# A change to a kernel

A Trainium2 kernel in raw Bass for eight cores. Each change is traced through the code before it is run; then its result is given, and at the end why.

## The kernel

This version passes the check below. Parts that the changes do not touch are left out, as marked.

~~~python
from contextlib import ExitStack
import concourse.bass as bass
from concourse import mybir
F32 = mybir.dt.float32
F16 = mybir.dt.float16
BF16 = mybir.dt.bfloat16
I32 = mybir.dt.int32
ALU = mybir.AluOpType
ACT = mybir.ActivationFunctionType
AX_X = mybir.AxisListType.X
P = 128
CORES = 8
QUADRANT = 32
LN_EPS = 1e-5
QBLOCK = 16
SCALE_FLOOR = 1e-12
MAGIC = 1.125 * 2.0 ** 22
NUDGE = 2.0 ** -22
X_LIFT, W_LIFT, H_LIFT = 2.0 ** 10, 2.0 ** 7, 2.0 ** -9
def chunks_of(count, size):
    return [(i, min(size, count - i)) for i in range(0, count, size)]
def live(n, count):
    return 0 <= n < count
class Programs:
    def __init__(self, span, sync, gpsimd, tensor, scalar, vector):
        self.span = span
        self.sync, self.gpsimd, self.tensor, self.scalar, self.vector = sync, gpsimd, tensor, scalar, vector
def broadcast(ap, shape):
    return ap.to_broadcast(list(shape))
class WeightQuantizer:
    GATE, UP, DOWN = range(3)
    def __init__(self, nc, ctx, ident, ident16, w_gate, w_up, w_down, gateT, upT, downT, downT_low, units, floors,
                 peak_bank, turn_banks):
        def sb(name, shape, dtype=F32):
            return ctx.enter_context(nc.sbuf_tensor(f"w_{name}", shape, dtype))
        def sem(name):
            return ctx.enter_context(nc.semaphore(f"w_{name}"))
# ... lines 38 to 66 left out
    def rows(self, j):
        t, k = self.jobs[j]
        return self.w[:, self.starts[j]:self.starts[j] + t * k]
    def blocks(self, tensor, j):
        t, k = self.jobs[j]
        start = self.starts[j] // QBLOCK
        return tensor[:, start:start + t * k // QBLOCK]
    def load_gate(self, sp):
        half, full = P // 2, self.full
        gate = self.rows(0).rearrange("p (m k) -> p m k", k=self.hidden)
        body = full * P
        sp.dma_start(gate[:, 0:full], self.w_gate[0:body].rearrange("(m p) k -> p m k", p=P)).then_inc(self.loaded[0], 16)
        sp.dma_start(gate[0:half, full], self.w_gate[body:self.inter]).then_inc(self.loaded[0], 16)
        sp.dma_start(gate[half:P, full], self.w_up[0:half]).then_inc(self.loaded[0], 16)
    def load_others(self, sp):
        sp.dma_start(self.rows(1).rearrange("p (m k) -> p m k", k=self.hidden),
                     self.w_up[P // 2:self.inter].rearrange("(m p) k -> p m k", p=P)).then_inc(self.loaded[1], 16)
        sp.dma_start(self.rows(2).rearrange("p (m k) -> p m k", k=self.inter),
                     self.w_down.rearrange("(m p) k -> p m k", p=P)).then_inc(self.loaded[2], 16)
    SCALE_STEPS = 3
# ... lines 87 to 100 left out
    def peaks_on_vector(self, dve):
        nc, half = self.nc, P // 2
        dve.wait_ge(self.scaled, self.SCALE_STEPS * 3)
        per_tile = self.hidden // QBLOCK
        middle = self.full * per_tile
        up_end = middle + (self.full + 1) * per_tile
        for column, part, first, end in ((self.GATE, slice(0, half), 0, middle + per_tile), (self.GATE, slice(half, P), 0, middle),
                                         (self.UP, slice(0, half), middle + per_tile, up_end), (self.UP, slice(half, P), middle, up_end),
                                         (self.DOWN, slice(0, P), up_end, self.scale.shape[1])):
            nc.vector.tensor_reduce(self.peaks[part, column:column + 1], self.scale[part, first:end], AX_X,
                                    ALU.max).then_inc(self.peaked, 1)
    PEAKED = 6
    def peaks_on_tensor(self, pe):
        pe.wait_ge(self.peaked, self.PEAKED)
        self.nc.tensor.transpose(self.peaks_ps, self.peaks[:], self.ident[:]).then_inc(self.peaks_turned, 1)
    def powers_on_vector(self, dve):
        nc = self.nc
        dve.wait_ge(self.peaks_turned, 1)
        nc.vector.tensor_reduce(self.peak[:], self.peaks_ps, AX_X, ALU.max).then_inc(self.peak_ready, 1)
        dve.wait_ge(self.peak_ready, 1)
        nc.vector.tensor_scalar(self.peak_bits[:], self.peak[:].bitcast(I32), 0x7F800000, None,
                                ALU.bitwise_and).then_inc(self.peak_ready, 1)
    def powers_on_tensor(self, pe):
        pe.wait_ge(self.peak_ready, 2)
        self.nc.tensor.matmul(self.unit_ps, broadcast(self.peak_bits[:].bitcast(F32), [3, P]), self.ident[0:3, 0:3],
                              start=True, stop=True).then_inc(self.unit_spread, 1)
    LIFTED = 12
    def lifts_on_vector(self, dve):
        nc, unit, inv_unit, units, products, ready = self.nc, self.unit, self.inv_unit, self.units, self.products, self.lift_ready
        IB, XB = self.inter // QBLOCK, self.hidden // QBLOCK
# ... lines 131 to 148 left out
    def multiply_on_pool(self, pool, j):
        t, k = self.jobs[j]
        blocks = t * k // QBLOCK
        pool.wait_ge(self.inverse_ready, j + 1)
        if j >= 2:
            pool.wait_ge(self.quantized, j - 1)
        self.nc.gpsimd.tensor_tensor(self.t[:, j % 2, 0:t * k].rearrange("p (b e) -> p b e", e=QBLOCK),
                                     self.rows(j).rearrange("p (b e) -> p b e", e=QBLOCK),
                                     broadcast(self.blocks(self.inverse, j).unsqueeze(2), [P, blocks, QBLOCK]),
                                     ALU.mult).then_inc(self.t_ready, 1)
    def magnitude_on_scalar(self, act, j):
        t, k = self.jobs[j]
        act.wait_ge(self.t_ready, j + 1)
        if j >= 1:
            act.wait_ge(self.quantized, j)
        self.nc.scalar.activation(self.magic[:, 0:t * k], self.t[:, j % 2, 0:t * k], ACT.Abs, scale=MAGIC).then_inc(self.magic_ready, 1)
# ... lines 165 to 190 left out
    def turn_rounds(self):
        rounds = []
        row_tiles = [(0, m) for m in range(self.full + 1)] + [(1, m) for m in range(self.full)]
        edge = self.inter
        for first, count in chunks_of(len(row_tiles), 4):
            for c in range(self.hidden // P):
                turns = [(self.rows(j)[:, m * self.hidden + c * P:m * self.hidden + (c + 1) * P], slice(i * P, (i + 1) * P))
                         for i, (j, m) in enumerate(row_tiles[first:first + count])]
                leaves = []
                for weight, dest, lo, hi in ((self.GATE, self.gateT, 0, edge), (self.UP, self.upT, edge, 2 * edge)):
                    begin, end = max(lo, first * P), min(hi, (first + count) * P)
                    if begin < end:
                        parts = [dest[:, o, c, begin - lo:end - lo] for o in range(2)]
                        leaves.append((weight, slice(begin - first * P, end - first * P), *parts))
                rounds.append((turns, max(j for j, _ in row_tiles[first:first + count]) + 1, leaves))
        D = self.hidden
        for first, count in chunks_of(self.downT.shape[1], 2):
            turns = []
            for c in range(first, first + count):
                at = (c - first) * D
                for i in range(D // P):
                    cols = slice(at + i * P, at + (i + 1) * P)
                    turns.append((self.down[:, i, c * P:(c + 1) * P], cols))
            rounds.append((turns, 3, [(self.DOWN, slice(0, count * D), self.downT[:, first:first + count],
                                       self.downT_low[:, first:first + count])]))
        return rounds
    def highs_through(self, r):
        return sum(len(leaves) for _, _, leaves in self.rounds[:r + 1])
    def lows_through(self, r):
        return self.highs_through(r)
    def bank(self, r):
        return self.turn_banks[:, r % self.turn_banks.shape[1]]
    def shaped(self, ap, like):
        return ap if len(like.shape) == 2 else ap.rearrange("p (a b) -> p a b", b=like.shape[2])
    def turn_on_tensor(self, pe, r):
        turns, jobs, _ = self.rounds[r]
        pe.wait_ge(self.quantized, jobs)
        before = r - self.turn_banks.shape[1]
        if before >= 0:
            pe.wait_ge(self.high_ready, self.highs_through(before))
            pe.wait_ge(self.low_ready, self.lows_through(before))
        for source, cols in turns:
            last = self.nc.tensor.transpose(self.bank(r)[:, cols], source, self.ident[:])
        last.then_inc(self.turned, 1)
    def high_on_scalar(self, act, r):
        act.wait_ge(self.turned, r + 1)
        act.wait_ge(self.lift_ready, self.LIFTED)
        for weight, cols, high, _ in self.rounds[r][2]:
            self.nc.scalar.activation(high, self.shaped(self.bank(r)[:, cols], high), ACT.Identity,
                                      scale=self.lift[:, weight:weight + 1]).then_inc(self.high_ready, 1)
    def low_on_vector(self, dve, r):
        leaves = self.rounds[r][2]
        dve.wait_ge(self.high_ready, self.highs_through(r))
        for weight, cols, high, low in leaves:
            self.nc.vector.scalar_tensor_tensor(low, self.shaped(self.bank(r)[:, cols], high), self.lift[:, weight:weight + 1], high,
                                                ALU.mult, ALU.subtract).then_inc(self.low_ready, 1)
def idle_products(nc, zeros, out, count):
    for _ in range(count):
        nc.tensor.matmul(out, zeros[:, 0:out.shape[0]], zeros[:], start=True, stop=True)
def gated_attention(nc, ctx, banks, zeros, ident, level_masks, load_ident, load_masks, load_state_space, later_loads, quantizer_of, x_in, x_res, Wq, bq, Wk, bk, Wv, bv, Wg, bg, Wo, bo, gamma, beta):
    batches, seq, D = x_in.shape
    S = Wq.shape[1]
    T = 4
    G = T * P
    groups = batches * seq // G
    per_batch = seq // G
    DC = D // P
    BASE = 32
    SMALL = 6
    HALVES = 2
    LEVELS = 8 * HALVES
    STEPS = 8 * HALVES
    assert S == P and per_batch == 2
    def sb(name, shape):
        return ctx.enter_context(nc.sbuf_tensor(name, shape, F32))
    def sem(name):
        return ctx.enter_context(nc.semaphore(name))
    w_qkg = sb("w_qkg", [P, 3, DC, S])
    w_v = sb("w_v", [P, DC, S])
    w_o = sb("w_o", [P, D])
    b_qkg = sb("b_qkg", [P, 3])
    bv_all = sb("bv_all", [P, S])
    bo_all = sb("bo_all", [P, D])
    gamma_all = sb("gamma_all", [P, D])
    beta_all = sb("beta_all", [P, D])
    minus_half, eps = sb("minus_half", [P, T]), sb("eps", [P, T])
    bn, ybn = sb("bn", [P, T, 6]), sb("ybn", [P, T, 6])
    x_mv = sb("x_mv", [P, 2, T, 2])
    x_rstd = sb("x_rstd", [P, 2, T])
    x_shift = sb("x_shift", [P, 2, T])
    minus_one = sb("minus_one", [P, T])
    y_mv = sb("y_mv", [P, T, 2])
    y_rstd, y_shift = sb("y_rstd", [P, T]), sb("y_shift", [P, T])
    norm = sb("norm", [P, T, D])
    residual = sb("residual", [P, 2, T, D])
    normT = sb("normT", [P, DC, G])
    qk = sb("qk", [P, 2, 2, G])
    g = sb("g", [P, 2, G])
    total = sb("total", [P, G])
    v = sb("v", [P, 2, T, S])
    masked = sb("masked", [P, SMALL, T, BASE])
    diagonal = sb("diagonal", [P, T, BASE])
    scoresT = sb("scoresT", [P, T, P])
    keys = sb("keys", [P, T, S])
    state = sb("state", [P, 2 * T, S])
    outT = keys[:].rearrange("p t s -> p (t s)")
    y = sb("y", [P, T, D])
    small_ps = banks[:, 0:2].rearrange("p b c -> p (b c)")
    off_ps = banks[:, 2].rearrange("p (t c) -> p t c", t=T)
    y_ps, proj_ps = banks[:, 3:5], banks[:, 5:8]
    keys_ps = out_ps = y_ps[:, 0, :]
    update_ps = y_ps[:, 1, :]
    idle_keys_ps, idle_update_ps = keys_ps[:, 0:2 * P], update_ps[:, 0:2 * P]
    zeros_ready = sem("zeros_ready")
    ident_in, masks_in, weights_in, biases_in, bo_in, beta_in, output_in, later_in = (
        sem("ident_in"), sem("masks_in"), sem("a_weights_in"), sem("a_biases_in"), sem("bo_in"), sem("beta_in"),
        sem("a_output_in"), sem("later_in"))
    x_loaded = [sem(f"x_loaded{i}") for i in range(2)]
    constants = sem("a_constants")
    bn_ready, x_stats, x_rstd_ready, norm_ready = sem("bn_ready"), sem("x_stats"), sem("x_rstd_ready"), sem("norm_ready")
    x_eps_ready, y_eps_ready = sem("x_eps_ready"), sem("y_eps_ready")
    x_shift_ready = sem("x_shift_ready")
    normT_done, normT_ready = sem("normT_done"), sem("normT_ready")
    q_done, k_done, g_done, v_done = sem("q_done"), sem("k_done"), sem("g_done"), sem("v_done")
    q_ready, k_ready, g_ready, v_ready = sem("q_ready"), sem("k_ready"), sem("g_ready"), sem("v_ready")
    level_done, decay_ready = sem("level_done"), sem("decay_ready")
    masked_ready, diagonal_ready = sem("masked_ready"), sem("diagonal_ready")
    off_ready, scores_ready = sem("off_ready"), sem("scores_ready")
    keys_done, keys_ready, update_done, state_ready = sem("keys_done"), sem("keys_ready"), sem("update_done"), sem("state_ready")
    out_done, outT_ready, y_done, y_ready = sem("out_done"), sem("outT_ready"), sem("y_done"), sem("y_ready")
    ybn_ready, y_stats, y_rstd_ready, z_ready = sem("ybn_ready"), sem("y_stats"), sem("y_rstd_ready"), sem("z_ready")
    y_shift_ready, scaled_ready = sem("y_shift_ready"), sem("scaled_ready")
    beta_ready, bo_ready, x1_ready = sem("beta_ready"), sem("bo_ready"), sem("x1_ready")
    x_view = x_in.rearrange("b (h t p) d -> (b h) p t d", t=T, p=P)
    tot = [g]
    at = 0
    for i in range(1, 8):
        n = G >> i
        tot.append(total[:, at:at + n])
        at += n
    quantizer = quantizer_of(ctx, update_ps, proj_ps)
    PLACES = 4
    ALL = (0, 1, 2)
    turn_places = [(groups, place) for place in range(PLACES)]
    rounds = len(quantizer.rounds)
    MULTIPLY_STEP, MAGNITUDE_STEP, ROUND_STEP = [0, 1, 3], [1, 2, 3], [1, 2, 3]
    BETA_STEP = [1, 2, 4, 4]
    MIDDLE = 4
    def rounds_at(k, place):
        if (k, place) not in turn_places:
            return ()
        i = turn_places.index((k, place))
        return range(i * rounds // len(turn_places), (i + 1) * rounds // len(turn_places))
    START_IDLE = 56
    LEVEL_IDLE = {(0, 1, 0): 16, (0, 5, 0): 20, (0, 7, 1): 4, (1, 7, 1): 4, (2, 7, 1): 4,
                  (3, 5, 0): 10, (3, 6, 1): 10, (3, 7, 1): 6}
    KEYS_IDLE, TURNED_IDLE, SCORES_IDLE, OUT_IDLE = [3, 3, 3, 12], 4, [4, 4, 4, 1], [0, 0, 0, 14]
    span = (-1, groups + 2)
    WEIGHTS, BIASES, OUTPUT = 16 * 4, 16 * 4, 16 * 2
    def tile(n, t):
        return x_res[:, bass.ds(n * T + t, 1), :].rearrange("p o d -> p (o d)")
    def sync(sp):
        def load(n, i):
            sp.dma_start(x_res[:, bass.ds(n * T, T), :], x_view[bass.ds(n, 1)].rearrange("o p t d -> p (o t) d")
                         ).then_inc(x_loaded[i], 16)
        load(0, 0)
        load_ident(sp, ident_in)
        for i, w in enumerate((Wq, Wk, Wg)):
            sp.dma_start(w_qkg[:, i], w.rearrange("(c p) s -> p c s", p=P)).then_inc(weights_in, 16)
        sp.dma_start(w_v[:], Wv.rearrange("(c p) s -> p c s", p=P)).then_inc(weights_in, 16)
        for i, b in enumerate((bq, bk, bg)):
            sp.dma_start(b_qkg[:, i:i + 1], b.rearrange("(p o) -> p o", o=1)).then_inc(biases_in, 16)
        sp.dma_start(bv_all[:], bv.partition_broadcast(P)).then_inc(biases_in, 16)
        sp.dma_start(bo_all[:], bo.partition_broadcast(P)).then_inc(bo_in, 16)
        load(1, 1)
        quantizer.load_gate(sp)
        load_masks(sp, masks_in)
        sp.dma_start(beta_all[:], beta.partition_broadcast(P)).then_inc(beta_in, 16)
        quantizer.load_others(sp)
        sp.dma_start(w_o[:], Wo).then_inc(output_in, 16)
        sp.dma_start(gamma_all[:], gamma.partition_broadcast(P)).then_inc(output_in, 16)
        for pair in range(1, groups // 2):
            for i in range(2):
                sp.wait_ge(x_loaded[i], pair * 16)
                load(pair * 2 + i, i)
        load_state_space(sp, later_in)
    def gpsimd(pool):
        nc.gpsimd.memset(zeros[:], 0.0).then_inc(zeros_ready, 1)
        nc.gpsimd.memset(minus_half[:], -0.5).then_inc(constants, 1)
        nc.gpsimd.memset(eps[:], LN_EPS).then_inc(constants, 1)
        nc.gpsimd.memset(minus_one[:], -1.0).then_inc(constants, 1)
        nc.gpsimd.memset(scoresT[:], 0.0).then_inc(constants, 1)
        pool.wait_ge(constants, 4)
        def add_bo(n, p):
            if n == 0:
                pool.wait_ge(bo_in, 16)
            pool.wait_ge(norm_ready, n + 1)
            if n >= 2:
                pool.wait_ge(y_ready, n - 1)
            nc.gpsimd.tensor_tensor(residual[:, p], norm[:], broadcast(bo_all[:].unsqueeze(1), [P, T, D]),
                                    ALU.add).then_inc(bo_ready, 1)
        def add_beta(n):
            if n == 0:
                pool.wait_ge(beta_in, 16)
            pool.wait_ge(norm_ready, n + 1)
            xn = x_res[:, bass.ds(n * T, T), :]
            nc.gpsimd.tensor_tensor(xn, xn, broadcast(beta_all[:].unsqueeze(1), [P, T, D]),
                                    ALU.add).then_inc(beta_ready, 1)
        def step(k, p, parts=ALL):
            if k == 0:
                add_bo(k, p)
            if live(k - 1, groups):
                pool.wait_ge(decay_ready, STEPS * (k - 1) + HALVES * MIDDLE)
                if k in BETA_STEP:
                    add_beta(BETA_STEP.index(k))
                elif k in MULTIPLY_STEP:
                    quantizer.multiply_on_pool(pool, MULTIPLY_STEP.index(k))
            if 1 in parts and live(k - 2, groups):
                n = k - 2
                pool.wait_ge(y_stats, n + 1)
                if n >= 1:
                    pool.wait_ge(z_ready, n)
                nc.gpsimd.tensor_tensor(y_rstd[:], y_mv[:, :, 1], eps[:], ALU.add).then_inc(y_eps_ready, 1)
                nc.gpsimd.tensor_tensor(y_shift[:], y_mv[:, :, 0], minus_one[:], ALU.mult).then_inc(y_eps_ready, 1)
                pool.wait_ge(y_eps_ready, 2 * n + 2)
                nc.gpsimd.tensor_tensor(y_rstd[:], y_rstd[:], minus_half[:], ALU.pow).then_inc(y_rstd_ready, 1)
                pool.wait_ge(y_rstd_ready, n + 1)
                nc.gpsimd.tensor_tensor(y_shift[:], y_shift[:], y_rstd[:], ALU.mult).then_inc(y_shift_ready, 1)
            if live(k + 1, groups):
                pool.wait_ge(x_stats, k + 2)
                if k >= 1:
                    pool.wait_ge(norm_ready, k)
                rstd = x_rstd[:, 1 - p]
                shift = x_shift[:, 1 - p]
                nc.gpsimd.tensor_tensor(rstd, x_mv[:, 1 - p, :, 1], eps[:], ALU.add).then_inc(x_eps_ready, 1)
                nc.gpsimd.tensor_tensor(shift, x_mv[:, 1 - p, :, 0], minus_one[:], ALU.mult).then_inc(x_eps_ready, 1)
                pool.wait_ge(x_eps_ready, 2 * k + 4)
                nc.gpsimd.tensor_tensor(rstd, rstd, minus_half[:], ALU.pow).then_inc(x_rstd_ready, 1)
                pool.wait_ge(x_rstd_ready, k + 2)
                nc.gpsimd.tensor_tensor(shift, shift, rstd, ALU.mult).then_inc(x_shift_ready, 1)
            if live(k - 1, groups):
                pool.wait_ge(decay_ready, STEPS * k)
            if k >= 1 and live(k, groups):
                add_bo(k, p)
            if k in MULTIPLY_STEP[:2]:
                quantizer.multiply_on_pool(pool, MULTIPLY_STEP.index(k))
            if 2 in parts and live(k - 2, groups):
                if k == 2:
                    pool.wait_ge(output_in, OUTPUT)
                pool.wait_ge(z_ready, k - 1)
                nc.gpsimd.tensor_tensor(y[:], y[:], broadcast(gamma_all[:].unsqueeze(1), [P, T, D]),
                                        ALU.mult).then_inc(scaled_ready, 1)
            if k == groups:
                add_beta(groups - 1)
        return step
    def tensor(pe):
        def level(n, p, i, half):
            if (n, i, half) in LEVEL_IDLE:
                if n >= 1:
                    pe.wait_ge(y_ready, n)
                idle_products(nc, zeros, idle_keys_ps, LEVEL_IDLE[n, i, half])
            if i == 0:
                if half == 0:
                    pe.wait_ge(q_ready, n + 1)
                    pe.wait_ge(k_ready, n + 1)
                    if n >= 1:
                        pe.wait_ge(masked_ready, n)
            else:
                pe.wait_ge(decay_ready, STEPS * n + HALVES * (i - 1) + half + 1)
            if i == SMALL and half == 0 and n >= 1:
                pe.wait_ge(off_ready, n)
            qn, kn = qk[:, p, 0], qk[:, p, 1]
            for c in range(half * T // HALVES, (half + 1) * T // HALVES):
                if i < SMALL:
                    for b in range(P // BASE):
                        t0 = c * P + b * BASE
                        last = nc.tensor.matmul(
                            small_ps[b * BASE:(b + 1) * BASE, (i * T + c) * BASE:(i * T + c + 1) * BASE],
                            kn[:, t0:t0 + BASE], qn[:, t0:t0 + BASE], start=True, stop=True)
                else:
                    m = 1 << (i - 1)
                    for b in range(P // (2 * m)):
                        j0, t0 = 2 * m * b, 2 * m * b + m
                        last = nc.tensor.matmul(off_ps[j0:j0 + m, c, t0:t0 + m],
                                                kn[:, c * P + j0:c * P + j0 + m],
                                                qn[:, c * P + t0:c * P + t0 + m], start=True, stop=True)
            last.then_inc(level_done, 1)
        def y_product(n):
            if n == 0:
                pe.wait_ge(output_in, OUTPUT)
                pe.wait_ge(quantizer.lift_ready, 1)
            pe.wait_ge(state_ready, T * n + T)
            idle_products(nc, zeros, idle_update_ps, OUT_IDLE[n])
            pe.wait_ge(outT_ready, n + 1)
            for t in range(T):
                last = nc.tensor.matmul(y_ps[:, t // 2, (t % 2) * D:(t % 2 + 1) * D],
                                        outT[:, t * P:(t + 1) * P], w_o[:], start=True, stop=True)
            last.then_inc(y_done, 1)
        def transposes(n, p, c):
            if c == 0:
                pe.wait_ge(norm_ready, n + 1)
            if n >= 1:
                pe.wait_ge(k_ready if c == 0 else g_ready, n)
            for t in range(T):
                last = nc.tensor.transpose(proj_ps[:, c, t * P:(t + 1) * P],
                                           norm[:, t, c * P:(c + 1) * P], ident[:])
            last.then_inc(normT_done, 1)
        def project(which, bank, c, done):
            last = nc.tensor.matmul(proj_ps[:, bank, :], w_qkg[:, which, c], normT[:, c],
                                    start=c == 0, stop=c == DC - 1)
            if c == DC - 1:
                last.then_inc(done, 1)
        def v_product(tiles, n, final):
            for t in tiles:
                for c in range(DC):
                    last = nc.tensor.matmul(proj_ps[:, 2, t * S:(t + 1) * S], normT[:, c, t * P:(t + 1) * P],
                                            w_v[:, c], start=c == 0, stop=c == DC - 1)
            if final:
                last.then_inc(v_done, 1)
        def turn(k, place):
            for i in rounds_at(k, place):
                if i == 0:
                    pe.wait_ge(k_ready, groups)
                    pe.wait_ge(g_ready, groups)
                    pe.wait_ge(v_ready, groups)
                quantizer.turn_on_tensor(pe, i)
        def step(k, p, parts=ALL):
            a, b = live(k, groups), live(k - 1, groups)
            n, r = k - 1, 1 - p
            if k == 0:
                pe.wait_ge(zeros_ready, 1)
                idle_products(nc, zeros, idle_keys_ps, START_IDLE)
                pe.wait_ge(ident_in, 16)
            if b:
# ... lines 525 to 557 left out
            if b:
                if n >= 1:
                    pe.wait_ge(y_ready, n)
                idle_products(nc, zeros, idle_keys_ps, KEYS_IDLE[n])
                pe.wait_ge(decay_ready, STEPS * n + STEPS)
                if n >= 1:
# ... lines 564 to 567 left out
            if b:
                idle_products(nc, zeros, idle_update_ps, TURNED_IDLE)
                pe.wait_ge(keys_ready, n + 1)
                for c in range(T):
# ... lines 572 to 574 left out
            if b:
                idle_products(nc, zeros, idle_keys_ps, SCORES_IDLE[n])
                pe.wait_ge(scores_ready, n + 1)
                for c in range(T):
# ... lines 579 to 593 left out
        def high_parts(k, place):
            for i in rounds_at(k, place):
                quantizer.high_on_scalar(act, i)
# ... lines 597 to 686 left out
            def decays(i):
                if b:
                    decay(n, r, i, 0)
                    decay(n, r, i, 1)
            def low_parts(place):
                for i in rounds_at(k, place):
                    quantizer.low_on_vector(dve, i)
            def round_part(part):
                if k in ROUND_STEP:
                    quantizer.round_on_vector(dve, ROUND_STEP.index(k), part)
                low_parts(part)
# ... lines 698 to 780 left out
            if b:
                dve.wait_ge(update_done, n + 1)
                dve.wait_ge(decay_ready, STEPS * n + STEPS)
                for t in range(T):
                    update = update_ps[:, t * S:(t + 1) * S]
                    leaving = state[:, (r * T + t + 1) % (2 * T)]
                    if n >= 1 or t:
                        dve.wait_ge(state_ready, T * n + t)
                    if r == 0 and t == 0:
                        last = nc.vector.tensor_copy(leaving, update)
                    else:
                        last = nc.vector.scalar_tensor_tensor(leaving, state[:, r * T + t], tot[7][:, t:t + 1], update,
                                                              ALU.mult, ALU.add)
                    last.then_inc(state_ready, 1)
            if k == 1:
                quantizer.powers_on_vector(dve)
        return step
    programs = Programs(span, sync, gpsimd, tensor, scalar, vector)
    programs.ALL, programs.groups, programs.group_tiles, programs.quantizer = ALL, groups, T, quantizer
    programs.later_in, programs.later_loads = later_in, later_loads
    programs.x1_ready, programs.y_ready = x1_ready, y_ready
    programs.masked_ready, programs.off_ready = masked_ready, off_ready
    return programs
class StateSpaceWeights:
    KINDS = 3
    def __init__(self, nc, ctx, conv_w, Win, A_log, Wout):
        def sb(what, shape):
            return ctx.enter_context(nc.sbuf_tensor(f"s_{what}", shape, F32))
        D, self.taps = conv_w.shape[0], conv_w.shape[2]
        self.N = A_log.shape[0]
        self.DC = D // P
        self.E = (Win.shape[1] - self.N) // 2 // self.N
        self.rows = (self.KINDS - 1) * QUADRANT + self.N
        assert self.E == 2
        self.w_in, self.w_mean = sb("w_in", [P, self.DC, Win.shape[1]]), sb("w_mean", [P, self.DC, self.rows])
        self.tap, self.conv_b = sb("tap", [P, self.DC, self.taps]), sb("conv_b", [P, self.DC])
        self.b_pair, self.b_mean = sb("b_pair", [self.N, self.KINDS, self.E]), sb("b_mean", [self.N, self.KINDS])
        self.a_log = sb("a_log", [self.N, 1])
        self.w_out = sb("w_out", [self.N + 1, D])
        self.loads = 6 + self.DC + self.E
    def load(self, sp, loaded, conv_w, conv_b, Win, b_in, Wout, b_out, A_log):
        N, E = self.N, self.E
        sp.dma_start(self.w_in[:], Win.rearrange("(c p) n -> p c n", p=P)).then_inc(loaded, 16)
        sp.dma_start(self.tap[:], conv_w.rearrange("(c p) o k -> p c (o k)", p=P)).then_inc(loaded, 16)
        for c in range(self.DC):
            sp.dma_start(self.conv_b[:, c:c + 1], conv_b[c * P:(c + 1) * P].rearrange("(p o) -> p o", o=1)).then_inc(loaded, 16)
        for i in range(E):
            sp.dma_start(self.b_pair[:, 0, i:i + 1], b_in[0:N].rearrange("(n o) -> n o", o=1)).then_inc(loaded, 16)
        sp.dma_start(self.b_pair[:, 1:], b_in[N:].rearrange("(k n e) -> n k e", n=N, e=E)).then_inc(loaded, 16)
        sp.dma_start(self.a_log[:], A_log.rearrange("(n o) -> n o", o=1)).then_inc(loaded, 16)
        sp.dma_start(self.w_out[0:N], Wout).then_inc(loaded, 16)
        sp.dma_start(self.w_out[N:N + 1], b_out.rearrange("(o d) -> o d", o=1)).then_inc(loaded, 16)
def feed_forwards_and_state_space(nc, ctx, banks, zeros, before, ident, ident16, x_res, gateT, upT, downT, downT_low, units, floors, ssm, seq, out_view):
    tiles, D = x_res.shape[1], x_res.shape[2]
    inter = gateT.shape[3]
    DC = D // P
    half = inter // 2
    XB, HB = D // QBLOCK, inter // QBLOCK
    B = HB + XB
    W = inter + D
    HC = 2 * inter // P
    HT_FIRST = 8
    whole = inter // P
    rest = inter - whole * P
    assert 2 * rest == P
    BANK = banks.shape[2]
    edge = inter - BANK
    H_BEHIND, Y_BEHIND = 3, 6
    STORE = 2
    GAP = 3
    turns = 2 * tiles + GAP
    N, TAPS, rows = ssm.N, ssm.taps, ssm.rows
    LEFT = (TAPS - 1) // 2
    RIGHT = TAPS - 1 - LEFT
    per_seq = seq // P
    sequences = tiles // per_seq
    HALF = seq // 2
    per_half = HALF // P
    FLAT = 1e-4
    DELTA, B_ROWS, C_ROWS = (slice(kind * QUADRANT, kind * QUADRANT + N) for kind in range(3))
    last_tile = [s * per_seq + (per_half if h == 0 else per_seq - 1) for s in range(sequences) for h in range(2)]
    START = [tile + Y_BEHIND + 2 + later for tile, later in zip(last_tile, (0, 1, 0, 1))]
    PROJECT_STEP = START
    TAP_STEP = [step - 1 for step in PROJECT_STEP]
    LOG_STEP = [step + 1 for step in PROJECT_STEP]
    SOFT_STEP = [step + 1 for step in LOG_STEP]
    SCAN_STEP = [step + 1 for step in SOFT_STEP]
    PAIRS = per_half // 2
    PAIR_STEP = [step + 1 + i for step in SCAN_STEP for i in range(PAIRS)]
    def sb(what, shape, dtype=F32):
        return ctx.enter_context(nc.sbuf_tensor(f"f_{what}", shape, dtype))
    def sem(what):
        return ctx.enter_context(nc.semaphore(f"f_{what}"))
    row_sum, mean, squares = sb("row_sum", [P, 2]), sb("mean", [P, 2]), sb("squares", [P, 2])
    rstd, shift, unused = sb("rstd", [P, 2]), sb("shift", [P, 2]), sb("unused", [P, 2, D])
    root = sb("root", [P, 2])
    minus_half, eps = units[:, 3:4], units[:, 4:5]
    t_all, magic, total = sb("t", [P, 2, W]), sb("magic", [P, W]), sb("total", [P, W])
    on_grid = sb("on_grid", [P, W], F16)
    scale, inverse = sb("scale", [P, 2, B]), sb("inverse", [P, B])
    high, low = sb("high", [P, 2, B, 2], BF16), sb("low", [P, 2, B, 2], F16)
    parts = sb("parts", [P, 2, 2, W], F16)
    xT = sb("xT", [P, 2, 2 * DC, P], F16)
    hT_two = (sb("hT", [P, HC, P], F16),
              before.quantizer.magic[:, 0:HC * P // 2].bitcast(F16).rearrange("p (c t) -> p c t", t=P))
    silu = sb("silu", [P, 2, inter])
    both_ps = banks[:, 0:3].rearrange("p b c -> p (b c)")
    gate_ps, up_ps = both_ps[:, 0:inter], both_ps[:, 3 * BANK - inter:3 * BANK]
    hT_ps = banks[:, 7].bitcast(F16).rearrange("p (c t) -> p c t", t=P)
    y_ps = banks[:, 6, 0:D]
    xT_s_ps = banks[:, 5]
    xT_ps = xT_s_ps[:, 0:DC * P].bitcast(F16).rearrange("p (c t) -> p c t", t=P)
    s_T_ps = xT_s_ps[:, DC * P:2 * DC * P].rearrange("p (c t) -> p c t", t=P)
    s_bn, s_mv, s_rstd = sb("s_bn", [P, 6]), sb("s_mv", [P, 2, 2]), sb("s_rstd", [P, 2])
    s_shift = sb("s_shift", [P, 2])
    s_eps, s_minus_one = sb("s_eps", [P, 1]), sb("s_minus_one", [P, 1])
    s_norm = sb("s_norm", [P, 2, D])
    s_normT = sb("s_normT", [P, sequences, DC, LEFT + seq + RIGHT])
    s_conv = sb("s_conv", [P, 2, DC, HALF])
    soft, decay, taylor, b_bar = (before.quantizer.w[0:N, i * HALF:(i + 1) * HALF] for i in range(4))
    state = before.quantizer.w[0:N, 4 * HALF:6 * HALF].rearrange("n (h l) -> n h l", h=2)
    gated = sb("gated", [N + 1, HALF])
    a, flat, a_neg, a_inv, a_flat, not_flat = (sb(w, [N, 1]) for w in ("a", "flat", "a_neg", "a_inv", "a_flat", "not_flat"))
    square_scale, square_bias, flat_rest = sb("square_scale", [N, 1]), sb("square_bias", [N, 1]), sb("flat_rest", [N, 1])
    b_neg, decay_bias = sb("b_neg", [N, 1]), sb("decay_bias", [N, 1])
    idle_ps = banks[3 * QUADRANT:, 3, 0:2 * P]
    s_ps, pair_ps = banks[0:rows, 3], banks[:, 4].rearrange("p (t d) -> p t d", t=2)
    sum_ready, mean_ready, squares_ready, var_ready, root_ready, shift_ready, norm_ready = (
        sem("sum_ready"), sem("mean_ready"), sem("squares_ready"), sem("var_ready"), sem("root_ready"),
        sem("shift_ready"), sem("norm_ready"))
    peaks, scale_ready, inverse_ready = sem("peaks"), sem("scale_ready"), sem("inverse_ready")
    high_ready, split_ready = sem("high_ready"), sem("split_ready")
    t_ready, magic_ready, summed, rounded, parts_ready = (
        sem("t_ready"), sem("magic_ready"), sem("summed"), sem("rounded"), sem("parts_ready"))
    xT_done, xT_ready = sem("xT_done"), sem("xT_ready")
    gate_done, up_done, silu_ready, h_ready = sem("gate_done"), sem("up_done"), sem("silu_ready"), sem("h_ready")
    hT_done, hT_ready, y_done, y_added = sem("hT_done"), sem("hT_ready"), sem("y_done"), sem("y_added")
    stored = sem("stored")
    s_cleared, s_w_step, s_w_ready, s_a_ready, s_a_step, s_bias_step = (
        sem("s_cleared"), sem("s_w_step"), sem("s_w_ready"), sem("s_a_ready"), sem("s_a_step"),
        sem("s_bias_step"))
    s_bn_ready, s_stats, s_eps_ready, s_rstd_ready, s_shift_ready, s_norm_ready = (
        sem("s_bn_ready"), sem("s_stats"), sem("s_eps_ready"), sem("s_rstd_ready"), sem("s_shift_ready"), sem("s_norm_ready"))
    s_T_done, s_normT_ready, tap_ready, conv_step = (
        sem("s_T_done"), sem("s_normT_ready"), sem("tap_ready"), sem("conv_step"))
    projected, evacuated, exp_ready, log_ready, soft_ready, decay_ready, taylor_ready = (
        sem("projected"), sem("evacuated"), sem("exp_ready"), sem("log_ready"), sem("soft_ready"),
        sem("decay_ready"), sem("taylor_ready"))
    scan_step, gated_ready, pair_done, pair_added = (
        sem("scan_step"), sem("gated_ready"), sem("pair_done"), sem("pair_added"))
    PARTS_IDLE = {3: 8, 18: 12}
    GATE_IDLE = {1: 18, 2: 7, 10: 6, 12: 12, 13: 9, 14: 10, 19: 4, 20: 34, 21: 26, 22: 4, 24: 9, 25: 12}
    NORM_IDLE = {16: 12, 17: 5, 18: 2}
    FIRST_H_IDLE = {16: 3, 17: 3, 18: 10, 35: 7, 36: 7, 37: 7}
    LAST_H_IDLE = {16: 5, 17: 5, 18: 3, 35: 3, 36: 4, 37: 3}
    span = (-3, turns + Y_BEHIND - 1)
    CLEARED = 7
    W_STEPS, A_STEPS, BIAS_STEPS = 5, 11, 3
    FOLDS = (TAPS - 1) * DC
    SCAN_STEPS = 4
    def live(n):
        return 0 <= n < tiles or tiles + GAP <= n < turns
    def through(n):
        return max(0, min(n + 1, tiles)) + max(0, min(n + 1, turns) - tiles - GAP)
    def slot_live(k):
        return live(k) or live(k - H_BEHIND)
    def slots_through(k):
        return sum(slot_live(i) for i in range(k + 1))
    def wait_some(eng, semaphore, count):
        if count > 0:
            eng.wait_ge(semaphore, count)
    def tile_of(n):
        return n if n < tiles else n - tiles - GAP
    def x_tile(i):
        return x_res[:, i, :]
    def tile(n):
        return x_tile(tile_of(n))
    def slot_blocks(slot):
        return slice(0 if live(slot - H_BEHIND) else HB, B if live(slot) else HB)
    def slot_cols(slot):
        return slice(0 if live(slot - H_BEHIND) else inter, W if live(slot) else inter)
    def by_block(ap):
        return ap.rearrange("p (b e) -> p b e", e=QBLOCK)
    def by_pair(ap):
        return ap.rearrange("p (b f e) -> p b f e", f=QBLOCK // 2, e=2)
    def head_tile(k, behind):
        i = k - Y_BEHIND - behind
        return i if 0 <= i < tiles else None
    def heads_before(k):
        return max(0, min(k - Y_BEHIND - 1, tiles))
    def half_cols(u):
        return HALF - (u % 2)
    def sync(sp):
        for j in range(tiles // STORE):
            sp.wait_ge(y_added, tiles + j * STORE + STORE)
            sp.dma_start(out_view[j], x_res[:, j * STORE:(j + 1) * STORE, :]).then_inc(stored, 16)
        sp.wait_ge(stored, 16 * (tiles // STORE))
    def gpsimd(pool):
        nc.gpsimd.memset(s_eps[:], LN_EPS).then_inc(s_cleared, 1)
        nc.gpsimd.memset(s_minus_one[:], -1.0).then_inc(s_cleared, 1)
        nc.gpsimd.memset(s_normT[:, :, :, 0:LEFT], 0.0).then_inc(s_cleared, 1)
        nc.gpsimd.memset(s_normT[:, :, :, LEFT + seq:], 0.0).then_inc(s_cleared, 1)
        nc.gpsimd.memset(s_conv[:, 1, :, HALF - 1:], 0.0).then_inc(s_cleared, 1)
        nc.gpsimd.memset(gated[:], 1.0).then_inc(s_cleared, 1)
        nc.gpsimd.memset(ssm.w_mean[:], 0.0).then_inc(s_cleared, 1)
        pool.wait_ge(s_cleared, CLEARED)
        def feed_forward(k):
            p = k % 2
            if slot_live(k):
                blocks, t = slot_blocks(k), by_block(t_all[:, p, slot_cols(k)])
                count = blocks.stop - blocks.start
                pool.wait_ge(inverse_ready, slots_through(k))
                nc.gpsimd.tensor_tensor(t, t, broadcast(inverse[:, blocks].unsqueeze(2), [P, count, QBLOCK]),
                                        ALU.mult).then_inc(t_ready, 1)
                pool.wait_ge(high_ready, slots_through(k))
                nc.gpsimd.tensor_tensor(low[:, p, blocks], broadcast(scale[:, p, blocks].unsqueeze(2), [P, count, 2]),
                                        high[:, p, blocks], ALU.subtract).then_inc(split_ready, 1)
            n = k + 2
            if live(n):
                pool.wait_ge(var_ready, through(n))
                here = slice(p, p + 1)
                nc.gpsimd.tensor_tensor(root[:, here], root[:, here], minus_half, ALU.pow).then_inc(root_ready, 1)
                pool.wait_ge(root_ready, through(n))
                wait_some(pool, norm_ready, through(n - 2))
                nc.gpsimd.tensor_tensor(rstd[:, here], root[:, here], s_minus_one[:], ALU.mult)
                nc.gpsimd.tensor_tensor(shift[:, here], mean[:, here], root[:, here], ALU.mult).then_inc(shift_ready, 1)
        def state_space_head(k):
            i = head_tile(k, 0)
            if i is not None:
                pool.wait_ge(s_stats, i + 1)
                wait_some(pool, s_norm_ready, i - 1)
                r, shift_of_s = s_rstd[:, i % 2:i % 2 + 1], s_shift[:, i % 2:i % 2 + 1]
                nc.gpsimd.tensor_tensor(r, s_mv[:, i % 2, 1:2], s_eps[:], ALU.add).then_inc(s_eps_ready, 1)
                pool.wait_ge(s_eps_ready, i + 1)
                nc.gpsimd.tensor_tensor(r, r, minus_half, ALU.pow).then_inc(s_rstd_ready, 1)
                pool.wait_ge(s_rstd_ready, i + 1)
                nc.gpsimd.tensor_scalar(shift_of_s, s_mv[:, i % 2, 0:1], r, -1.0, ALU.mult, ALU.mult).then_inc(s_shift_ready, 1)
        def step(k):
            if k == span[0]:
                pool.wait_ge(before.quantizer.lift_ready, before.quantizer.LIFTED)
            state_space_head(k)
            feed_forward(k)
        return step
    def tensor(pe):
        def transpose_h(n, first, last_chunk):
            sides = parts[:, (n + H_BEHIND) % 2]
            for c in range(first, min(last_chunk, 2 * whole)):
                o, at = c // whole, c % whole * P
                last = nc.tensor.transpose(hT_ps[:, c - first], sides[:, o, at:at + P], ident16[:])
            if last_chunk == HC:
                for o in range(2):
                    last = nc.tensor.transpose(hT_ps[o * rest:(o + 1) * rest, HC - 1 - first], sides[:, o, whole * P:inter],
                                               ident16[:])
            last.then_inc(hT_done, 1)
        def transpose_x(n):
            sides = parts[:, n % 2]
            for c in range(2 * DC):
                first = inter + c % DC * P
                last = nc.tensor.transpose(xT_ps[:, c], sides[:, c // DC, first:first + P], ident16[:])
            last.then_inc(xT_done, 1)
        def project(n, w, out, first, end):
            passes = [(c, 0, c % DC) for c in range(2 * DC)] + [(c, 1, c) for c in range(DC)]
            for j, (c, side, wc) in enumerate(passes):
                last = nc.tensor.matmul(out[:, first:end], xT[:, n % 2, c], w[:, side, wc, first:end],
                                        start=j == 0, stop=j == len(passes) - 1)
            return last
        def feed_forward(k):
            x, h = k - 2, k - 5
            if x == 0:
                pe.wait_ge(before.masked_ready, before.groups)
                pe.wait_ge(before.off_ready, before.groups)
                pe.wait_ge(before.quantizer.high_ready, before.quantizer.highs_through(before.quantizer.last))
                pe.wait_ge(before.quantizer.low_ready, before.quantizer.lows_through(before.quantizer.last))
            idle_products(nc, zeros, idle_ps, PARTS_IDLE.get(x, 0))
            if slot_live(x):
                pe.wait_ge(parts_ready, slots_through(x))
            if live(x):
                wait_some(pe, xT_ready, through(x - 1))
                wait_some(pe, s_normT_ready, heads_before(k))
                transpose_x(x)
            if live(h):
                wait_some(pe, hT_ready, 2 * through(h - 1))
                transpose_h(h, 0, HT_FIRST)
            if live(x):
                if x == 1:
                    pe.wait_ge(before.y_ready, before.groups)
                idle_products(nc, zeros, idle_ps, GATE_IDLE.get(x, 0))
                pe.wait_ge(xT_ready, through(x))
                wait_some(pe, silu_ready, through(x - 1))
                project(x, gateT, gate_ps, 0, BANK)
                wait_some(pe, h_ready, through(x - 1))
                state_space_transpose(k)
                project(x, gateT, gate_ps, BANK, inter)
                project(x, upT, up_ps, 0, edge).then_inc(gate_done, 1)
            else:
                idle_products(nc, zeros, idle_ps, NORM_IDLE.get(x, 0))
                state_space_transpose(k)
            if live(h):
                idle_products(nc, zeros, idle_ps, FIRST_H_IDLE.get(x, 0))
                pe.wait_ge(hT_ready, 2 * through(h) - 1)
                transpose_h(h, HT_FIRST, HC)
            if live(x):
# ... lines 1083 to 1097 left out
        def state_space_pair(k):
            if k in PAIR_STEP:
                j = PAIR_STEP.index(k)
                pe.wait_ge(gated_ready, j // PAIRS + 1)
                wait_some(pe, pair_added, j)
                for t in range(2):
                    first = ((j % PAIRS) * 2 + t) * P
                    last = nc.tensor.matmul(pair_ps[:, t], gated[:, first:first + P], ssm.w_out[:],
                                            start=True, stop=True)
                last.then_inc(pair_done, 1)
        def state_space_transpose(k):
            i = head_tile(k, 1)
            if i is not None:
                pe.wait_ge(s_norm_ready, i + 1)
                wait_some(pe, s_normT_ready, i)
                wait_some(pe, xT_ready, through(k - 2))
                for c in range(DC):
                    last = nc.tensor.transpose(s_T_ps[:, c], s_norm[:, i % 2, c * P:(c + 1) * P], ident[:])
                last.then_inc(s_T_done, 1)
# ... lines 1117 to 1128 left out
        def step(k):
            feed_forward(k)
# ... lines 1131 to 1195 left out
        def row_sums(n):
            if live(n):
                if n < tiles:
                    act.wait_ge(before.x1_ready, n // before.group_tiles + 1)
                else:
                    act.wait_ge(pair_added, tile_of(n) // 2 + 1)
                wait_some(act, mean_ready, through(n - 2))
                wait_some(act, sum_ready, through(n - 1))
                nc.scalar.activation(unused[:, 0], tile(n), ACT.Identity,
                                     accum_out=row_sum[:, n % 2:n % 2 + 1]).then_inc(sum_ready, 1)
        def state_space_normalize(k):
            i = head_tile(k, 0)
            if i is not None:
                act.wait_ge(s_shift_ready, i + 1)
                wait_some(act, s_T_done, i - 1)
                nc.scalar.activation(s_norm[:, i % 2], x_tile(i), ACT.Identity, scale=s_rstd[:, i % 2:i % 2 + 1],
                                     bias=s_shift[:, i % 2:i % 2 + 1]).then_inc(s_norm_ready, 1)
        def state_space_projections(k):
            if k in LOG_STEP:
                u = LOG_STEP.index(k)
                act.wait_ge(projected, u + 1)
                wait_some(act, soft_ready, u)
                wait_some(act, taylor_ready, u)
                nc.scalar.activation(soft, s_ps[DELTA], ACT.Abs, bias=ssm.b_mean[:, 0:1]).then_inc(evacuated, 1)
        def state_space_logarithms(k):
            if k in LOG_STEP:
                u = LOG_STEP.index(k)
                nc.scalar.preload_act_table_set("natural_log_exp_and_others")
                act.wait_ge(evacuated, u + 1)
                nc.scalar.activation(soft, soft, ACT.Exp, scale=-1.0).then_inc(exp_ready, 1)
                act.wait_ge(exp_ready, u + 1)
                nc.scalar.activation(soft, soft, ACT.Ln, bias=1.0).then_inc(log_ready, 1)
        def state_space_decays(k):
            if k in SOFT_STEP:
                u = SOFT_STEP.index(k)
                act.wait_ge(soft_ready, u + 1)
                act.wait_ge(s_a_step, A_STEPS)
                act.wait_ge(s_bias_step, BIAS_STEPS)
                wait_some(act, gated_ready, u)
                nc.scalar.activation(decay, soft, ACT.Exp, scale=a_neg[:], bias=decay_bias[:]).then_inc(decay_ready, 1)
                nc.scalar.activation(taylor, soft, ACT.Square, scale=square_scale[:], bias=square_bias[:]).then_inc(taylor_ready, 1)
        def first_tap(k):
            if k in TAP_STEP:
                u = TAP_STEP.index(k)
                s, h, cols = u // 2, u % 2, half_cols(u)
                act.wait_ge(s_normT_ready, last_tile[u] + 1)
                wait_some(act, projected, u - 1)
                for c in range(DC):
                    nc.scalar.activation(s_conv[:, h, c, 0:cols], s_normT[:, s, c, h * HALF:h * HALF + cols], ACT.Identity,
                                         scale=ssm.tap[:, c, 0:1], bias=ssm.conv_b[:, c:c + 1]).then_inc(tap_ready, 1)
        def state_space_evict(k):
            i = head_tile(k, 1)
            if i is not None:
                if i == 0:
                    act.wait_ge(s_cleared, CLEARED)
                act.wait_ge(s_T_done, i + 1)
                s, first = i // per_seq, LEFT + (i % per_seq) * P
                nc.scalar.activation(s_normT[:, s, :, first:first + P], s_T_ps, ACT.Identity).then_inc(s_normT_ready, 1)
        def step(k):
            if k == span[0]:
                act.wait_ge(before.later_in, before.later_loads)
                nc.scalar.activation(a[:], ssm.a_log[:], ACT.Exp).then_inc(s_a_ready, 1)
            feed_forward(k)
            state_space_normalize(k)
            first_tap(k)
# ... lines 1261 to 1388 left out
        def scale_inputs(k):
            if k in SOFT_STEP:
                u = SOFT_STEP.index(k)
                dve.wait_ge(decay_ready, u + 1)
                nc.vector.tensor_scalar(b_bar, decay, 1.0, a_inv[:], ALU.subtract, ALU.mult).then_inc(scan_step, 1)
# ... lines 1394 to 1410 left out
        def step(k):
            feed_forward(k)
            if k == 0:
                coefficients()
            if k == 1:
                weights()
            scale_inputs(k)
        return step
    return Programs(span, sync, gpsimd, tensor, scalar, vector)
def hybrid_block(nc, inputs, level_masks_in, ident_in, out):
# ... lines 1421 to 1425 left out
    with ExitStack() as ctx:
        x_res = ctx.enter_context(nc.sbuf_tensor("x_res", [P, tiles, D], F32))
        ident = ctx.enter_context(nc.sbuf_tensor("ident_sb", [P, P], F32))
        ident16 = ctx.enter_context(nc.sbuf_tensor("ident16", [P, P], F16))
        zeros = ctx.enter_context(nc.sbuf_tensor("zeros", [P, 2 * P], F16))
        gateT = ctx.enter_context(nc.sbuf_tensor("gateT", [P, 2, D // P, inter], F16))
        upT = ctx.enter_context(nc.sbuf_tensor("upT", [P, 2, D // P, inter], F16))
        downT = ctx.enter_context(nc.sbuf_tensor("downT", [P, -(-inter // P), D], F16))
        downT_low = ctx.enter_context(nc.sbuf_tensor("downT_low", [P, -(-inter // P), D], F16))
        units = ctx.enter_context(nc.sbuf_tensor("units", [P, 5], F32))
        floors = ctx.enter_context(nc.sbuf_tensor("floors", [P, (inter + D) // QBLOCK], F32))
        level_masks = ctx.enter_context(nc.sbuf_tensor("level_masks_sb", list(level_masks_in.shape), F32))
# ... lines 1438 to 1441 left out
        def quantizer_of(inner, peak_bank, turn_banks):
            return WeightQuantizer(nc, inner, ident, ident16, inputs["L0_ffn_w_gate"], inputs["L0_ffn_w_up"],
                                   inputs["L0_ffn_w_down"], *parts, peak_bank, turn_banks)
        def load_ident(sp, loaded):
            sp.dma_start(ident[:], ident_in).then_inc(loaded, 16)
        def load_masks(sp, loaded):
            sp.dma_start(level_masks[:], level_masks_in).then_inc(loaded, 16)
        def load_state_space(sp, loaded):
            ssm.load(sp, loaded, conv_w, conv_b, Win, b_in, Wout, b_out, A_log)
        banks = ctx.enter_context(nc.psum_tensor("banks", [P, 8, 512], F32))
# ... lines 1452 to 1456 left out
        BEFORE = (1, 4, 5, 6, 7)
# ... lines 1458 to 1462 left out
        def run(attend, forward):
            for layer, k, parts in turns:
                if layer == "attention":
                    attend(k, k % 2, parts)
                else:
                    forward(k)
        with nc.Block() as block:
            @block.sync
            def _(sp):
                attention.sync(sp)
                layers.sync(sp)
            @block.gpsimd
            def _(pool):
                run(attention.gpsimd(pool), layers.gpsimd(pool))
            @block.tensor
            def _(pe):
                run(attention.tensor(pe), layers.tensor(pe))
            @block.scalar
            def _(act):
                run(attention.scalar(act), layers.scalar(act))
            @block.vector
            def _(dve):
                run(attention.vector(dve), layers.vector(dve))
def level_mask_table(base=32):
    import numpy as np
    key, query = np.arange(P)[:, None] % base, np.arange(base)[None, :]
    levels = [key == query]
    for m in (1, 2, 4, 8, 16):
        levels.append((key // (2 * m) == query // (2 * m)) & (key % (2 * m) < m) & (query % (2 * m) >= m))
    return np.ascontiguousarray(np.stack(levels, 1).astype(np.float32))
def kernel(**inputs):
# ... lines 1494 to 1503 left out
    for name in inputs:
        shape = (per_core,) + x.shape[1:] if name == x_name else arrays[name].shape
        args[name] = nc.dram_tensor(name, shape, F32, kind="ExternalInput").ap()
    arrays["level_masks"], arrays["identity"] = level_mask_table(), np.eye(P, dtype=np.float32)
    consts = [nc.dram_tensor(n, arrays[n].shape, F32, kind="ExternalInput").ap() for n in ("level_masks", "identity")]
    out = nc.dram_tensor("out", args[x_name].shape, F32, kind="ExternalOutput").ap()
# ... lines 1510 to 1514 left out
~~~

## The check

Each version is built for the chip and then run in the instruction-level simulator with its race detector on. The run must end, and the outputs must be finite and agree with the reference within bounds. A version can fail by a data race, a semaphore race, a deadlock, NaN or inf, wrong values, a read of memory that it has not written, or a refusal by the build. The simulator fills memory that was never written with NaN and refuses most reads of bytes that still belong to an earlier tile.

## Change 1, to the kernel above

~~~diff
--- before.py
+++ after.py
@@ -341,10 +341,10 @@
             return ()
         i = turn_places.index((k, place))
         return range(i * rounds // len(turn_places), (i + 1) * rounds // len(turn_places))
-    START_IDLE = 56
-    LEVEL_IDLE = {(0, 1, 0): 16, (0, 5, 0): 20, (0, 7, 1): 4, (1, 7, 1): 4, (2, 7, 1): 4,
+    START_IDLE = 62
+    LEVEL_IDLE = {(0, 1, 0): 26, (0, 5, 0): 26, (0, 7, 1): 4, (1, 7, 1): 4, (2, 7, 1): 4,
                   (3, 5, 0): 10, (3, 6, 1): 10, (3, 7, 1): 6}
-    KEYS_IDLE, TURNED_IDLE, SCORES_IDLE, OUT_IDLE = [3, 3, 3, 12], 4, [4, 4, 4, 1], [0, 0, 0, 14]
+    KEYS_IDLE, TURNED_IDLE, SCORES_IDLE, OUT_IDLE = [3, 3, 3, 20], 5, [7, 7, 7, 6], [0, 0, 0, 26]
     span = (-1, groups + 2)
     WEIGHTS, BIASES, OUTPUT = 16 * 4, 16 * 4, 16 * 2
     def tile(n, t):
@@ -928,8 +928,8 @@
         sem("decay_ready"), sem("taylor_ready"))
     scan_step, gated_ready, pair_done, pair_added = (
         sem("scan_step"), sem("gated_ready"), sem("pair_done"), sem("pair_added"))
-    PARTS_IDLE = {3: 8, 18: 12}
-    GATE_IDLE = {1: 18, 2: 7, 10: 6, 12: 12, 13: 9, 14: 10, 19: 4, 20: 34, 21: 26, 22: 4, 24: 9, 25: 12}
+    PARTS_IDLE = {3: 14, 14: 7, 18: 12, 22: 18}
+    GATE_IDLE = {1: 18, 2: 7, 10: 6, 12: 16, 13: 12, 14: 10, 19: 4, 20: 44, 21: 31, 22: 4, 24: 13, 25: 17}
     NORM_IDLE = {16: 12, 17: 5, 18: 2}
     FIRST_H_IDLE = {16: 3, 17: 3, 18: 10, 35: 7, 36: 7, 37: 7}
     LAST_H_IDLE = {16: 5, 17: 5, 18: 3, 35: 3, 36: 4, 37: 3}
~~~

### Trace

1. The diff, hunk by hunk.
 - `START_IDLE` 56 to 62: count of idle matmuls into `idle_keys_ps` (bank 3, columns 0 to 255) at k = 0.
 - `LEVEL_IDLE`: (0,1,0) 16 to 26 and (0,5,0) 20 to 26, same target. No key is added.
 - `KEYS_IDLE[3]` 12 to 20 and `SCORES_IDLE` [4,4,4,1] to [7,7,7,6], into bank 3; `TURNED_IDLE` 4 to 5 and `OUT_IDLE[3]` 14 to 26, into `idle_update_ps` (bank 4, columns 0 to 255).
 - `PARTS_IDLE`: 3 goes 8 to 14, and keys 14: 7 and 22: 18 are new. `GATE_IDLE`: 12, 13, 20, 21, 24, 25 rise, with no new key. Both write `idle_ps = banks[3 * QUADRANT:, 3, 0:2 * P]`: bank 3, partitions 96 to 127.

2. Does a larger count move any semaphore? `idle_products` runs `nc.tensor.matmul(out, zeros[:, 0:out.shape[0]], zeros[:], start=True, stop=True)` with no `then_inc`. No semaphore value changes anywhere.

3. Are the operands legal and written? `zeros` is [P, 256] F16, and outputs are [128, 256] or [32, 256] F32, 1 KiB within one bank. Pool's memset raises `zeros_ready`, and PE does `pe.wait_ge(zeros_ready, 1)` before the first idle product; later PE work follows it. That line closes the read.

4. Hunk 1, counts already nonzero. A call with count 16 already writes the same bytes at the same program point, so 26 adds more writes between the same neighbours. START_IDLE precedes all use of bank 3. For n = 0, levels 1 and 5 occur before the keys of group 0; the guard `if n >= 1: pe.wait_ge(y_ready, n)` covers later groups.

5. `SCORES_IDLE` goes to bank 3 after the key transposes. Could it overwrite keys still being read? It stands after `pe.wait_ge(keys_ready, n + 1)` in the `TURNED_IDLE` block, so bank 3 has been evacuated. The out products follow it on PE. For n = 3 the count goes 1 to 6, still nonzero before and after.

6. `TURNED_IDLE` writes bank 4 before `keys_ready`. Bank 4's earlier reader is y of group n−1, covered by `pe.wait_ge(y_ready, n)` for n ≥ 1; the quantizer's `peak_bank` is also `update_ps`. At k = 1, n = 0, are `peaks_ps` or `unit_ps` live? `powers_on_vector` comes at the end of step k = 1 on DVE, after `state_ready`; PE's peak products lie in partly left-out lines. The call was 4 long at the same place, so no new neighbour arises. `y_product` waits `quantizer.lift_ready, 1` before group 0's bank 4 use, and `OUT_IDLE[0]` stays 0.

7. `OUT_IDLE[3]` = 26 follows `pe.wait_ge(state_ready, T * n + T)`: 16 for n = 3, so DVE has read every update from bank 4. `y_product` then overwrites the bank with start=True. Closed.

8. New key `PARTS_IDLE[14]`: x = 14 is k = 16. Its call stands before `if slot_live(x): pe.wait_ge(parts_ready, ...)`. Who else uses bank 3? `s_ps = banks[0:rows, 3]`, with `rows = (KINDS - 1) * QUADRANT + N` = 64 + N. If N ≤ 32, rows stop at or before partition 96, so quadrant 3 is untouched. `C_ROWS` begins at 64 with N rows; N itself is assigned from an unprinted shape, but the quadrant layout of three kinds requires N ≤ 32.

9. Could ACT reading `s_ps[DELTA]` collide with the idle write in the same bank? The Trainium skill's PSUM page says collisions are per bank × quadrant, and different quadrants of one bank run clean. Also, a `first_mm` clears bits only over the quadrants written, so an open accumulation in `s_ps` is not disturbed. GATE_IDLE at 20 and 21 already runs during the projection steps.

10. Is attention's bank 3 still read at k = 16? At x = 1, `pe.wait_ge(before.y_ready, before.groups)` precedes GATE_IDLE[1]. PARTS_IDLE's earliest key is 3, PE's next steps after that wait, so keys 14 and 22 come later still. The turn banks are `proj_ps`, banks 5 to 7, not 3.

11. Key 22: k = 24, x = 22. With tiles = 16 from four groups of four (the four-entry lists agree), turns = 35 and x = 22 is live. PE holds no lock while idling, so delay alone cannot deadlock waits that count semaphores. GATE_IDLE at 12, 13, 20, 21, 24 and 25 keeps its places, ahead of `xT_ready`.

12. Could later timing expose a race hidden before? Every printed consumer waits on a semaphore, and the added products sit on PE's in-order stream. No step found a fault. The riskiest new access is the quadrant-3 write of keys 14 and 22 beside `s_ps`; `idle_ps = banks[3 * QUADRANT:, 3, 0:2 * P]` with the `y_ready` wait closes it. The forecast is a pass.

Verdict before the run: it passes the check (chance of passing: 95 in 100).

### Result

The version passed the check. It also gave the right result on a Trainium2 chip.

## Why change 1 passed

A near version failed with a data race:

~~~text
PsumBankConflict: PSUM bank conflict (core 0): PE WRITE(banks) and the earlier DVE READ(banks) both use PSUM bank 3, partitions 96-127, and nothing orders them: the earlier instruction is DVE instruction #304 and engine PE is only synchronized with DVE instructions through #293.
Prior Instruction I-6294 : DVE TensorTensor wait:S[bo_ready]>=4 out=[dt.float32@y_set:[[1024, 128], [1, 1024]]] in=[dt.float32@banks_set+1536:[[4096, 128], [1, 1024]], dt.float32@residual_set+1024:[[2048, 128], [1, 1024]]] op=AluOpType.add  update:S[y_ready]++1
[cut]
~~~

From that version to this one:

~~~diff
--- before.py
+++ after.py
@@ -929,5 +929,5 @@
     scan_step, gated_ready, pair_done, pair_added = (
         sem("scan_step"), sem("gated_ready"), sem("pair_done"), sem("pair_added"))
-    PARTS_IDLE = {1: 7, 3: 14, 14: 7, 18: 12, 22: 18}
+    PARTS_IDLE = {3: 14, 14: 7, 18: 12, 22: 18}
     GATE_IDLE = {1: 18, 2: 7, 10: 6, 12: 16, 13: 12, 14: 10, 19: 4, 20: 44, 21: 31, 22: 4, 24: 13, 25: 17}
     NORM_IDLE = {16: 12, 17: 5, 18: 2}
~~~

`idle_ps` is bank 3, partitions 96 to 127, and attention's `y_ps = banks[:, 3:5]` includes that same bank. DVE's last read of it, the residual add for group 3, raises `y_ready` to 4. PE must therefore not idle there until it is ordered after that read, which `if x == 1: pe.wait_ge(before.y_ready, before.groups)` ensures.

In `feed_forward`, the `PARTS_IDLE` call stands above that wait and the `GATE_IDLE` call below it. The passing table's smallest `PARTS_IDLE` key is 3, two steps after the wait. `GATE_IDLE[1]` comes just after it within its own step.

The near version differs only by the entry `1: 7`, which puts seven writes above the wait in the same step. The waits at x = 0 cover `masked_ready`, `off_ready`, `high_ready` and `low_ready`, not `y_ready`. Its message names the pair: a PE write, and a DVE add reading from `banks_set+1536` (bank 3) that updates `y_ready`. The rule that two engines on one bank and quadrant must be ordered comes from the message and from the Trainium skill's PSUM page.

The other raised counts repeat writes already made at the same points. New keys 14 and 22 fall long after the wait, in a quadrant that `s_ps` does not use as long as N is at most 32.

The trace in hindsight. The forecast was right. Step 10 decided it, by placing key 3 after the `y_ready` wait.

Step 6 is false in "before group 0's bank 4 use". The `lift_ready` wait stands in `y_product`, which also needs `state_ready` at 4, so group 0's update products have already written bank 4.

Step 9 is false in "GATE_IDLE at 20 and 21 already runs during the projection steps". x = 20 and 21 are k = 22 and 23, while `PROJECT_STEP` is 12, 16, 20, 24. The existing `GATE_IDLE` entries that do fall there are `GATE_IDLE[10]`, `GATE_IDLE[14]` and `GATE_IDLE[22]`, at k = 12, 16 and 24; `NORM_IDLE[18]` and `FIRST_H_IDLE[18]` also run there, at k = 20.

Steps 4, 5 and 6 rest partly on left-out PE lines, and step 8 on an unprinted N. The result settles those doubts for this version.

To carry over. When a table of idle matmuls gains a key, find where its call stands relative to the wait that frees the scratch bank from its last reader, and check that the first key falls after that wait, not merely in the same step.
